# A change to a kernel

A Trainium2 kernel in raw Bass. Each change is traced through the code before it is run; then its result is given, and at the end why.

## The inputs

From the reference program:

~~~python
kernel_name = 'mk_hybrid_d1_jaxref_r8_591ad9'
~~~

The reference program's inputs, by name, type and shape:

~~~text
L0_attn_a_hidden_states: float32 [8, 512, 128]
L0_attn_a_ln_weight: float32 [128]
L0_attn_a_ln_bias: float32 [128]
L0_attn_a_k_weight: float32 [512, 128]
L0_attn_a_q_weight: float32 [512, 128]
L0_attn_a_bias: float32 [128]
L0_attn_b_w_qkv: float32 [384, 128]
L0_attn_b_w_out: float32 [128, 128]
L0_ffn_gate_w: float32 [128, 8]
L0_ffn_gate_b: float32 [8]
L0_ffn_w1: float32 [8, 128, 512]
L0_ffn_b1: float32 [8, 512]
L0_ffn_w2: float32 [8, 512, 128]
L0_ffn_b2: float32 [8, 128]
L0_ffn_ws1: float32 [128, 512]
L0_ffn_bs1: float32 [512]
L0_ffn_ws2: float32 [512, 128]
L0_ffn_bs2: float32 [128]
~~~

## The kernel

This version passes the check below. Parts that the changes do not touch are left out, as marked.

~~~python
from contextlib import ExitStack
import numpy as np
import concourse.bass as bass
from concourse import mybir
ALU = mybir.AluOpType
ACT = mybir.ActivationFunctionType
F32 = mybir.dt.float32
F16 = mybir.dt.float16
BF16 = mybir.dt.bfloat16
U32 = mybir.dt.uint32
I32 = mybir.dt.int32
AX = mybir.AxisListType
RMAX = bass.bass_isa.ReduceOp.max
P = 128
LN_EPS = 1e-5
HEADS, HEAD_DIM = 16, 8
E = 8
TPG = 4
GT = TPG * P
HB = 4
X_SCALE = 1024.0
ROW = 2 * P + 4
AT_DEST, AT_GATE = 2 * P, 2 * P + 2
HALF_PI = float(np.pi / 2)
CLIP = float(np.float32(1.0 - 1e-6))
ROOT_MAX = float(1.0 / np.sqrt(1.0 - CLIP * CLIP))
GUARD = float((1e-12 * np.pi ** 9) ** 2)
# ... lines 28 to 33 stand in the diff
    engine.wait_ge(semaphore, value)
def settle(engine, passed):
    engine.sem_inc(passed, 1)
def steps(engine, count, unroll, parts, table=None):
    most = max(lag for lag, _ in parts)
    first = unroll * (1 + -(-max(0, most - 1) // unroll)) if unroll > 2 else 2 * -(-(most + 1) // 2)
    loops = max(0, (count - first) // unroll)
    def straight(s):
        for lag, part in parts:
            u = s - lag
            if 0 <= u < count:
                part(u, u // unroll, u % unroll, *(table(u, 1) if table else ()))
    if loops < 2:
        for s in range(count + most):
            straight(s)
        return
    for s in range(first):
        straight(s)
    with engine.Fori(0, loops) as i:
        known = {}
        for k in range(unroll):
            for lag, part in parts:
                c = (k - lag) % unroll
                h = i + (first + k - lag - c) // unroll
                if table and k - lag not in known:
                    known[k - lag] = table(i * unroll + (first + k - lag), 1)[0]
                part(h * unroll + c, h, c, *([known[k - lag]] if table else ()))
    for s in range(first + loops * unroll, count + most):
        straight(s)
def build(nc, x_in, ln_w, ln_b, k_w, q_w, a_bias, w_qkv, w_out, gate_w, gate_b,
          w1, b1, w2, b2, ws1, bs1, ws2, bs2, out):
    B, S, D = x_in.shape
    NG = B * S // GT
    NT = NG * TPG
    TOK = NT * P
    assert D == P and S == GT
    REGION = TOK + RU
    UNITS = (2 * TOK + E * (RU - 1)) // RU
    UNITS = -(-UNITS // 4) * 4
    SPARE = UNITS - 2 * TOK // RU
    HT = NT // 2
    PADS = E + SPARE
    NA = 2 * NG
    EARLY = 4
    WE = (E + 1) * HB * P
    routed = nc.dram_tensor("routed_rows", [E * REGION + SPARE * RU, ROW // 2], I32).ap()
    results = nc.dram_tensor("expert_results", [2 * TOK + PADS * RU, D], F32).ap()
    ctx = ExitStack()
    with ctx:
        def sb(name, shape, dt=F32):
            return ctx.enter_context(nc.sbuf_tensor(name, shape, dt))
        def sem(name):
            return ctx.enter_context(nc.semaphore(name))
        X = sb("X", [P, NT, D])
# ... lines 88 to 91 left out
        def carve(shape):
            n = int(np.prod(shape))
            ap = big[:, carved[0]:carved[0] + n]
            carved[0] += n
            names = "abcd"[:len(shape)]
            sizes = dict(zip(names, shape))
            return ap.rearrange(f"p ({' '.join(names)}) -> p {' '.join(names)}", **sizes)
# ... lines 99 to 113 left out
        onesb, before = sb("onesb", [P, P], BF16), sb("before", [P, P], BF16)
# ... lines 115 to 123 left out
        S1, S2, SG, SH = (scl[:, i:i + 1] for i in range(4))
        INV1, INV2, INVG, SB = (scl[:, i:i + 1] for i in range(4, 8))
# ... lines 126 to 136 left out
        SC, RR = sb("SC", [P, 4, 1024]), sb("RR", [P, 4, 1024])
# ... lines 138 to 141 left out
        HF = SC
# ... lines 143 to 147 left out
        HH = carve([2 * HB * GT // 2]).bitcast(F16).rearrange("p (r b t) -> p r b t", r=2, b=HB)
        HL = carve([2 * HB * GT // 2]).bitcast(F16).rearrange("p (r b t) -> p r b t", r=2, b=HB)
        HHF, HLF = HH.rearrange("p r b t -> p r (b t)"), HL.rearrange("p r b t -> p r (b t)")
        CBS, CT = carve([2, TPG, E + 1]), carve([2, TPG, P])[0:E + 1]
        SLQ = sb("SLQ", [P, 4, TPG, 2], U32)
# ... lines 153 to 155 left out
        IXF, SLF = sb("IXF", [P, NT, 2]), sb("SLF", [P, NT, 2])
# ... lines 157 to 161 left out
        UE, UR, UM = sb("UE", [P, UNITS]), sb("UR", [P, UNITS]), sb("UM", [P, UNITS])
        URI = sb("URI", [P, UNITS], I32)
        UW, UB = sb("UW", [P, UNITS], I32), sb("UB", [P, UNITS], I32)
        routing_at = carved[0]
        LG, MX = carve([NT, E]), carve([NT, 8])
        IX = carve([NT, 8]).bitcast(U32)
        OH, CB2, EX, PLACE = carve([2, HT, E]), carve([2, HT, E]), carve([E, HT]), carve([HT, E])
# ... lines 169 to 179 stand in the diff
        QF, KF = carve([2, GT]), carve([2, TPG, D])
        QP, KP = carve([2, GT]), carve([2, TPG, D])
        QM, KM = YSQ, RN
        VF = carve([2, TPG, D + 1])
        KVM = carve([2, D + HEADS])
        NRM, RNR = carve([2, TPG, HEADS]), carve([2, TPG, HEADS])
        OB2 = carve([2, TPG, D])
        OT = carve([2, GT])
        assert carved[0] <= NA * 1024, carved[0]
# ... lines 189 to 199 stand in the diff
                ("value", (0, 0), (0, 0), (per, per))]
        for layer in range(2):
            if layer:
                USES.append(("linear", (3 * per, 3 * per), (2 * per, 2 * per), (2 * per, 2 * per)))
            for half in "ab":
# ... lines 205 to 211 stand in the diff
        def used(ring, part, slot):
            n = 0
            for name, *rings in USES:
                if name == part:
                    return n
                n += rings["ABC".index(ring)][slot]
            raise ValueError(part)
        def read(ring, part, slot, n):
            return used(ring, part, slot) + n + 1
        names = """x_loaded kw_loaded small_loaded w1_loaded w2_loaded consts_made
# ... lines 222 to 225 left out
            s_ready u_ready r_ready
            at_ready sq_ready p3_ready s6_ready p9_ready o_ready ss_ready rx_ready
            xh_ready xl_ready xt_ready gate_ready route_step pm_ready counts_ready places_ready
            gap_ready th_ready routed_out_ready rows_ready
# ... lines 230 to 239 stand in the diff
        ROUTE_STEPS = 2 * HT + 14
# ... lines 241 to 251 stand in the diff
            at = (n + NA - CHUNKS + 1) % NA
            return big[:, at * 1024:(at + 1) * 1024]
        def weight_part(c):
            return slice(c % (CHUNKS // 2) * 2 * WE // CHUNKS, (c % (CHUNKS // 2) + 1) * 2 * WE // CHUNKS)
# ... lines 256 to 258 left out
        def table_values(engine_type, table, stride):
            def values(u, n):
                _, found = nc.values_load_multi_w_load_instructions(
                    table[0:1, bass.ds(u, n)], [engine_type], min_val=0, max_val=(E - 1) * stride,
# ... lines 263 to 267 left out
        def _(sp):
            grouped = X[:].rearrange("p (g t) d -> p g t d", t=TPG)
            for half in range(2):
                mine = slice(half * NG // 2, (half + 1) * NG // 2)
                sp.dma_start(grouped[:, mine, :, :], x_view[:, mine, :, :]).then_inc(s["x_loaded"], 16)
            sp.dma_start(KW[:], k_w.rearrange("(b p) d -> p b d", p=P)).then_inc(s["kw_loaded"], 16)
# ... lines 274 to 280 left out
            for dst, src in small:
                sp.dma_start(dst, src).then_inc(s["small_loaded"], 16)
# ... lines 283 to 285 left out
            sp.dma_start(w1_stage[:, E * HB * P:WE], ws1).then_inc(s["w1_loaded"], 16)
            sp.dma_start(w2_stage[:, 0:E * HB * P].rearrange("p (e h d) -> p e h d", e=E, h=HB),
                         w2.rearrange("e (h p) d -> p e h d", p=P)).then_inc(s["w2_loaded"], 16)
            sp.dma_start(w2_stage[:, E * HB * P:WE].rearrange("p (h d) -> p h d", h=HB),
                         ws2.rearrange("(h p) d -> p h d", p=P)).then_inc(s["w2_loaded"], 16)
            for layer in range(2):
                sp.wait_ge(s["table_ready"], layer + 1)
                sp.wait_ge(s["pads_made"], 2)
                for e in range(E):
                    row = sp.value_load(PADI[0:1, e:e + 1], min_val=0, max_val=E * REGION - RU)
                    sp.dma_start(routed[bass.ds(row, RU), :].rearrange("(r p) n -> p r n", p=P),
                                 pad_rows[:, e, :, :].bitcast(I32)).then_inc(s["pads_stored"], 16)
                if layer == 0:
                    for t in range(SPARE):
                        r0 = E * REGION + t * RU
                        sp.dma_start(routed[r0:r0 + RU, :].rearrange("(r p) n -> p r n", p=P),
                                     pad_rows[:, E + t, :, :].bitcast(I32)).then_inc(s["pads_stored"], 16)
                sp.wait_ge(s["pads_stored"], 16 * (E * (layer + 1) + SPARE))
# ... lines 304 to 311 stand in the diff
                    sp.dma_start_transpose(XT2[:, k, :, :], unit[:, 0:2 * P]).then_inc(xt_turned[k], 16)
# ... lines 313 to 321 stand in the diff
                                 results_view[:, bass.ds(g, 1), :]).then_inc(yg_loaded[k], 16)
                steps(sp, NG, 4, [(0, load_results)])
            def store(g, h, k):
                sp.wait_ge(s["x_moe"], NG + 1 + g)
                sp.dma_start(out_view[:, bass.ds(g, 1), :, :],
                             grouped[:, bass.ds(g, 1), :, :]).then_inc(s["stored"], 16)
            steps(sp, NG, 2, [(0, store)])
            sp.wait_ge(s["stored"], 16 * NG)
        @block.gpsimd
        def _(pool):
            made = [0]
            def const(ins):
                made[0] += 1
                ins.then_inc(s["consts_made"], 1)
# ... lines 336 to 368 left out
            pool.wait_ge(s["k_squares"], HB)
            pool.tensor_scalar(kss[:], kss[:], 1e-24, None, ALU.max).then_inc(s["k_prepared"], 1)
            pool.wait_ge(s["k_prepared"], 1)
            power(krs[:], kss[:], HB).then_inc(s["k_rs"], 1)
# ... lines 373 to 386 left out
            def x_scale(n, h, k):
# ... lines 388 to 391 left out
                wait(pool, c_read[slot], used("C", "value", slot) + h)
# ... lines 393 to 401 left out
            pool.iota(pad_rows[:, :, :, AT_DEST:AT_GATE].bitcast(I32),
                      pattern=[[RU, PADS], [P, RS_TILES], [0, 1]], base=2 * TOK,
                      channel_multiplier=1).then_inc(s["pads_made"], 1)
            for layer in range(2):
                if layer:
                    pool.wait_ge(s["x_moe"], 1)
                    pool.memset(VF[:, :, :, D:D + 1], 1.0).then_inc(s["ones_made"], 1)
                def scatter(g, h, slot):
                    pool.wait_ge(s["rows_ready"], 4 * (layer * NG + g + 1))
                    settle(pool, s["pool_passed"])
                    for t in range(TPG):
                        for c in range(2):
                            pool.indirect_dma_start(
                                routed, bass.IndirectOffsetOnAxis(ap=SLQ[:, slot, t, c:c + 1], axis=0),
                                XHL[:, slot, t, c, :].bitcast(I32), None).then_inc(scattered[slot], 16)
# ... lines 417 to 430 stand in the diff
                act.wait_ge(s["var_ready"], n)
                act.activation(EST[:], VA[:], ACT.Abs_reciprocal_sqrt).then_inc(s["root_ready"], 1)
            act.wait_ge(s["kw_loaded"], 16)
            for b in range(HB):
                act.activation(junk[:, b, :], KW[:, b, :], ACT.Square,
                               accum_out=kss[:, b:b + 1]).then_inc(s["k_squares"], 1)
            def query_affine(g, h, k):
# ... lines 438 to 440 left out
                act.activation(YSQ[:, k, :], PBk[k][:], ACT.Square, scale=LNW[:],
                               bias=LNB[:]).then_inc(s["ysq_a"], 1)
                act.activation(QT[:, bass.ds(g * GT, GT)], PBk[k][:], ACT.Identity, scale=LNW[:],
                               bias=LNB[:]).then_inc(b_read[k], 1)
            def query_norm(g, h, k):
                act.wait_ge(s["norm_a"], g + 1)
                wait(act, s["qt_a"], g - 1)
                act.activation(RN[:, k, :], PC[k][:], ACT.Abs_reciprocal_sqrt,
                               bias=tiny[:]).then_inc(c_read[k], 1)
# ... lines 450 to 453 left out
            def score_square(n, h, k):
# ... lines 455 to 457 left out
                act.activation(SC[:, k, :], PA[k % 2][:], ACT.Square).then_inc(s["u_ready"], 1)
# ... lines 459 to 465 left out
            def angle(n, h, k):
                wait(act, s["p9_ready"], n - 3)
                act.activation(RR[:, k, :], z_slot(n), ACT.Arctan).then_inc(s["at_ready"], 1)
            def angle_square(n, h, k):
                act.wait_ge(s["at_ready"], n + 1)
                act.activation(SC[:, k, :], RR[:, k, :], ACT.Square, bias=halfpi[:]).then_inc(s["sq_ready"], 1)
            def sixth(n, h, k):
                act.wait_ge(s["p3_ready"], n + 1)
                act.activation(SC[:, k, :], RR[:, k, :], ACT.Square).then_inc(s["s6_ready"], 1)
# ... lines 475 to 484 left out
            act.wait_ge(s["k_squares"], HB)
# ... lines 486 to 492 left out
            for layer in range(2):
                if layer:
                    root(roots(2))
                    def lin_exp(g, h, k):
# ... lines 497 to 503 left out
                        act.activation(VF[:, k, :, 0:D], kv[:, :, D:2 * D], ACT.Copy).then_inc(a_read[k], 1)
                        act.wait_ge(s["l_q_ready"], g + 1)
                        wait(act, s["l_qf"], g - 1)
                        act.activation(QM[:, k, :], PC[k][:], ACT.Exp).then_inc(s["l_qe"], 1)
                        act.activation(QP[:, k, :], PC[k][:], ACT.Relu).then_inc(c_read[k], 1)
                    def lin_turn_out(g, h, k):
                        act.wait_ge(s["l_ot"], g + 1)
                        wait(act, s["l_fin"], g - 1)
                        act.activation(OT[:, k, :], PA[k][:, 0:GT], ACT.Copy).then_inc(a_read[k], 1)
                    def lin_turn_x(g, h, k):
                        act.wait_ge(s["l_xt"], g + 1)
                        wait(act, s["l_q_ready"], g - 1)
                        act.activation(XTF[:, k, :], PBk[k][:], ACT.Copy).then_inc(b_read[k], 1)
# ... lines 517 to 523 left out
                def turn(g, h, k, half):
                    n = layer * NG + g
                    act.wait_ge(s["xt_ready"], n + 1)
                    act.activation(XT[:, bass.ds(g, 1), :, :].rearrange("p a c t -> p (a c t)"),
                                   PBk[k][:].bitcast(F16), ACT.Copy).then_inc(b_read[k], 1)
                def shared_gelu(n, h, k, early=False):
# ... lines 530 to 534 left out
                    for b in range(2):
                        col = E * HB + 2 * (k % 2) + b
                        ins = act.activation(HF[:, k, b * GT:(b + 1) * GT], PA[k % 2][:, b * GT:(b + 1) * GT],
                                             ACT.Gelu, scale=INV1, bias=B1T[:, col:col + 1])
                    ins.then_inc(a_read[k % 2], 1)
                root(roots(1 + 2 * layer))
                wait(act, s["hl_ready"], layer * NA)
                wait(act, s["rhl_ready"], layer * UNITS)
# ... lines 543 to 554 left out
                def gates_slot(n, h, k):
# ... lines 556 to 559 left out
                    act.activation(CBS[:, slot, :, :], CB[:, bass.ds(g * TPG, TPG), :],
                                   ACT.Copy).then_inc(s["cbs_ready"], 1)
                def turn_gates(n, h, k):
# ... lines 563 to 567 left out
                    act.activation(CT[:, slot, :, :].rearrange("p t c -> p (t c)"),
                                   PBk[slot][0:E + 1, :], ACT.Copy).then_inc(b_read[slot], 1)
                act.wait_ge(s["routed_out_ready"], 2 * (layer + 1))
                steps(act, NA, 4, [(0, gates_slot), (0, shared_gelu), (1, turn_gates)])
# ... lines 572 to 586 stand in the diff
            pe.wait_ge(s["consts_made"], CONSTS)
            pe.wait_ge(s["k_normed"], HB)
            for b in range(HB):
                last = pe.transpose(PBk[0][:, b * P:(b + 1) * P], KW[:, b, :], ident[:])
            last.then_inc(s["setup_t"], 1)
            pe.wait_ge(s["small_loaded"], 16 * 12)
            for b in range(3):
                pe.transpose(PBk[1][:, b * P:(b + 1) * P], WQKV[:, b, :], ident[:])
            pe.transpose(PBk[1][:, 3 * P:4 * P], WO[:], ident[:]).then_inc(s["setup_t"], 1)
            nb = (E + 1) * HB
            pe.transpose(PC[0][:, 0:nb], B1R[:], ident[0:nb, 0:nb]).then_inc(s["setup_t"], 1)
            def query_turn(g, h, k):
                pe.wait_ge(s["xn_done"], TPG * (g + 1))
                wait(pe, b_read[k], used("B", "query", k) + h)
                for t in range(TPG):
                    last = pe.transpose(PBk[k][:, t * P:(t + 1) * P], XN[:, k, t, :], ident[:])
                last.then_inc(s["yt_a"], 1)
            def query_sum(g, h, k):
                pe.wait_ge(s["ysq_a"], g + 1)
                wait(pe, c_read[k], used("C", "query", k) + h)
                pe.matmul(PC[k][:], onesf[:], YSQ[:, k, :]).then_inc(s["norm_a"], 1)
            steps(pe, NG, 2, [(1, query_sum), (0, query_turn)])
            def score(n, h, k):
                wait(pe, s["qt_a"], 2 * h + k // 2 + 1)
                wait(pe, a_read[k % 2], used("A", "score", k % 2) + 2 * h + k // 2)
# ... lines 612 to 619 left out
            def value(n, h, k):
# ... lines 621 to 624 left out
                wait(pe, c_read[slot], used("C", "value", slot) + h)
# ... lines 626 to 631 left out
            for layer in range(2):
                if layer:
                    part = "linear"
                    def lin_kv(g, h, k):
                        pe.wait_ge(b_read[k], read("B", part, k, 2 * h))
                        wait(pe, a_read[k], used("A", part, k) + 3 * h)
# ... lines 638 to 641 left out
                    def lin_q(g, h, k):
                        wait(pe, c_read[k], used("C", part, k) + 2 * h)
                        pe.matmul(PC[k][:], WQKVT[:, 0:D], XTF[:, k, :]).then_inc(s["l_q_ready"], 1)
                    def lin_state(g, h, k):
                        pe.wait_ge(s["l_kf"], g + 1)
                        pe.wait_ge(a_read[k], read("A", part, k, 3 * h))
                        wait(pe, b_read[k], used("B", part, k) + 2 * h + 1)
# ... lines 649 to 652 left out
                    def lin_out(g, h, k):
                        pe.wait_ge(b_read[k], read("B", part, k, 2 * h + 1))
                        pe.wait_ge(s["l_qf"], g + 1)
                        wait(pe, a_read[k], used("A", part, k) + 3 * h + 1)
# ... lines 657 to 660 left out
                    def lin_turn_out(g, h, k):
                        pe.wait_ge(a_read[k], read("A", part, k, 3 * h + 1))
# ... lines 663 to 665 left out
                    def lin_turn_x(g, h, k):
                        pe.wait_ge(s["xn_done"], 2 * NT + TPG * (g + 1))
                        wait(pe, b_read[k], used("B", part, k) + 2 * h)
# ... lines 669 to 671 left out
                    def lin_project(g, h, k):
                        pe.wait_ge(a_read[k], read("A", part, k, 3 * h + 2))
                        wait(pe, c_read[k], used("C", part, k) + 2 * h + 1)
# ... lines 675 to 680 left out
                def turn(g, h, k, half):
                    gp, n = f"gate{layer}{half}", layer * NG + g
                    pe.wait_ge(s["xl_ready"], n + 1)
                    wait(pe, b_read[k], used("B", gp, k) + h)
# ... lines 685 to 692 left out
                def gate(g, h, k, half):
                    gp = f"gate{layer}{half}"
                    pe.wait_ge(b_read[k], read("B", gp, k, h))
                    wait(pe, c_read[k], used("C", gp, k) + h)
# ... lines 697 to 702 left out
                sp_ = f"shared{layer}"
                def shared_up(n, h, k, early=False):
# ... lines 705 to 707 left out
                    wait(pe, a_read[k % 2], used("A", sp_, k % 2) + 2 * h + k // 2)
# ... lines 709 to 720 left out
                for half in range(2):
# ... lines 722 to 726 left out
                    for ring, weights, done in ((0, onesb, "counts_ready"), (1, before, "places_ready")):
                        wait(pe, c_read[ring], used("C", f"route{layer}{'ab'[half]}", ring))
                        pe.matmul(PC[ring][:, 0:HT * E], weights[:], pm).then_inc(s[done], 1)
                def gate_turn(n, h, k):
# ... lines 731 to 734 left out
                    wait(pe, b_read[slot], used("B", sp_, slot) + h)
# ... lines 736 to 738 left out
                def shared_down(n, h, k):
# ... lines 740 to 743 left out
                    wait(pe, c_read[slot], used("C", sp_, slot) + h)
                    pe.wait_ge(b_read[slot], read("B", sp_, slot, h))
                    for t in range(TPG):
                        o = PC[slot][:, t * D:(t + 1) * D]
                        for b in range(HB):
                            c = (E * HB + b) * P
                            hh, hl = HH[:, slot, b, t * P:(t + 1) * P], HL[:, slot, b, t * P:(t + 1) * P]
                            pe.matmul(o, hh, W2H[:, c:c + P], start=(b == 0), stop=False)
                            pe.matmul(o, hh, W2L[:, c:c + P], start=False, stop=False)
                            pe.matmul(o, hl, W2H[:, c:c + P], start=False, stop=False)
# ... lines 754 to 767 stand in the diff
                    last.then_inc(s["rh_ready"], 1)
# ... lines 769 to 788 stand in the diff
            xg = lambda g: bass.ds(g * TPG, TPG)
            def tile_rows(t):
                return X[:, bass.ds(t, 1), :].rearrange("p a d -> p (a d)")
            def bn(norm, g):
                for t in range(TPG):
                    dve.bn_stats(BN[:, bass.ds(g * TPG + t, 1), :].rearrange("p a n -> p (a n)"),
                                 tile_rows(g * TPG + t)).then_inc(s["bn_done"], 1)
            stat_steps = [0]
            def statistics(norm):
                dve.wait_ge(s["bn_done"], NT * (norm + 1))
                wait(dve, s["xn_done"], NT * norm)
                def step(ins):
                    stat_steps[0] += 1
                    ins.then_inc(s["stat_step"], 1)
# ... lines 803 to 837 left out
            def query(g, h, k):
                dve.wait_ge(c_read[k], read("C", "query", k, h))
# ... lines 840 to 847 left out
            dve.tensor_copy(KT[:], PBk[0][:]).then_inc(b_read[0], 1)
            dve.wait_ge(s["setup_t"], 2)
            dve.tensor_copy(WOT[:], PBk[1][:, 3 * P:4 * P]).then_inc(s["wot_copied"], 1)
            dve.tensor_copy(WQKVT[:], PBk[1][:, 0:3 * P]).then_inc(b_read[1], 1)
            dve.wait_ge(s["setup_t"], 3)
            dve.tensor_copy(B1T[:], PC[0][:, 0:(E + 1) * HB]).then_inc(c_read[0], 1)
# ... lines 854 to 869 left out
            dve.wait_ge(c_read[0], 1)
# ... lines 871 to 874 left out
            def scale(ins):
                made[0] += 1
                ins.then_inc(s["scales_made"], 1)
# ... lines 878 to 901 left out
            def tangent(n, h, k):
# ... lines 903 to 905 left out
                dve.scalar_tensor_tensor(z_slot(n), SC[:, k, :], ROOT_MAX, PA[k % 2][:], ALU.min,
                                         ALU.mult).then_inc(a_read[k % 2], 1)
# ... lines 908 to 917 left out
            def ninth(n, h, k):
# ... lines 919 to 921 left out
                dve.tensor_tensor(PB[:, slot, 2 * (k % 2):2 * (k % 2) + 2, :].rearrange("p b t -> p (b t)"),
                                  RR[:, k, :], SC[:, k, :], ALU.mult).then_inc(s["p9_ready"], 1)
            def add_values(n, h, k):
# ... lines 925 to 929 left out
                for t in range(TPG):
                    row = X[:, bass.ds(g * TPG + t, 1), :].rearrange("p a d -> p (a d)")
                    last = dve.scalar_tensor_tensor(row, PC[slot][:, t * D:(t + 1) * D],
                                                    RX[:, slot, t:t + 1], row, ALU.mult, ALU.add)
                last.then_inc(c_read[slot], 1)
                dve.wait_ge(c_read[slot], read("C", "value", slot, h))
                settle(dve, s["dve_passed"])
                bn(1, g)
# ... lines 938 to 944 stand in the diff
                        dve.wait_ge(c_read[k], read("C", "linear", k, 2 * h + 1))
                        settle(dve, s["dve_passed"])
                        bn(3, g)
                    def lin_normalise(g, h, k):
# ... lines 949 to 951 left out
                    def lin_elu(g, h, k):
# ... lines 953 to 957 left out
                        dve.wait_ge(c_read[k], read("C", "linear", k, 2 * h))
# ... lines 959 to 961 left out
                    def lin_mask(g, h, k):
# ... lines 963 to 966 left out
                        dve.tensor_scalar(KVM[:, k, D:D + HEADS], mask[:, D:D + HEADS],
                                          PBk[k][:, D:D + 1], None, ALU.mult).then_inc(b_read[k], 1)
                    def lin_divide(g, h, k):
# ... lines 970 to 977 left out
                        dve.tensor_tensor(OB2[:, k, :, :].rearrange("p t (n e) -> p t n e", n=HEADS),
                                          o[:, :, 0:D].rearrange("p t (n e) -> p t n e", n=HEADS),
                                          RNR[:, k, :, :].unsqueeze(3).to_broadcast([P, TPG, HEADS, HEAD_DIM]),
                                          ALU.mult).then_inc(a_read[k], 1)
                    def lin_add(g, h, k):
                        dve.wait_ge(s["l_fin"], g + 1)
                        dve.tensor_tensor(X[:, xg(g), :], PC[k][:].rearrange("p (t d) -> p t d", t=TPG),
                                          X[:, xg(g), :], ALU.add).then_inc(c_read[k], 1)
# ... lines 986 to 999 left out
                def logits(g, h, k, half):
                    n = layer * NG + g
                    dve.wait_ge(s["gate_ready"], n + 1)
                    dve.scalar_tensor_tensor(
                        LG[:, xg(g), :], PC[k][:, 0:TPG * E].rearrange("p (t e) -> p t e", t=TPG), INVG,
                        GB[:].unsqueeze(1).to_broadcast([P, TPG, E]), ALU.mult, ALU.add).then_inc(c_read[k], 1)
                def routing(half):
# ... lines 1007 to 1010 left out
                    def step(*several):
                        for ins in several:
                            n[0] += 1
                            ins.then_inc(s["route_step"], 1)
# ... lines 1015 to 1017 left out
                    for k in range(2):
                        dve.wait_ge(c_read[k], read("C", f"gate{layer}{letter}", k, per // 2 - 1))
# ... lines 1020 to 1039 left out
                    dve.tensor_tensor(PADF[:], EX[:, :, HT - 1], tiles[:, :, HT - 1],
                                      ALU.add).then_inc(c_read[0], 1)
                    dve.wait_ge(s["places_ready"], done)
                    dve.tensor_tensor(PLACE, PC[1][:, 0:HT * E].rearrange("p (t e) -> p t e", t=HT),
                                      EX.rearrange("p e t -> p t e"), ALU.add).then_inc(c_read[1], 1)
                    for k in range(2):
                        dve.wait_ge(c_read[k], read("C", rt, k, 0))
                    step(*[dve.tensor_tensor(SLT[:, c, :, :], PLACE, OH[:, c, :, :], ALU.mult)
                           for c in range(2)])
                    for c in range(2):
                        ins = dve.tensor_reduce(SLF[:, mine, c], SLT[:, c, :, :], AX.X, ALU.add)
                        if c == 0:
                            step(ins)
                    ins.then_inc(s["routed_out_ready"], 1)
                    assert n[0] == done * ROUTE_STEPS, n[0]
                    dve.wait_ge(s["routed_out_ready"], done)
                def rows(g):
# ... lines 1057 to 1066 left out
                def shared_split(n, h, k):
                    m, slot = layer * NA + n, k // 2
                    dve.wait_ge(a_read[k % 2], read("A", sp_, k % 2, 2 * h + k // 2))
# ... lines 1070 to 1073 left out
                    dve.tensor_scalar(HH[:, slot, b, :], hf, SH, None, ALU.mult).then_inc(s["hh_ready"], 1)
# ... lines 1075 to 1077 left out
                def shared_add(n, h, k):
# ... lines 1079 to 1082 left out
                    dve.scalar_tensor_tensor(X[:, xg(g), :], PC[slot][:].rearrange("p (t d) -> p t d", t=TPG),
                                             INV2, X[:, xg(g), :], ALU.mult, ALU.add).then_inc(c_read[slot], 1)
                def table():
                    n = [layer * TABLE_STEPS]
                    def step(ins):
                        n[0] += 1
                        ins.then_inc(s["table_step"], 1)
                        dve.wait_ge(s["table_step"], n[0])
                    one = slice(0, 1)
                    step(dve.tensor_tensor(CN[one], PADF[one], region_of[one], ALU.subtract))
# ... lines 1093 to 1100 stand in the diff
                    step(dve.tensor_tensor_scan(CUM[one], onesf[one, 0:E], NTF[one], 0.0, ALU.mult, ALU.add))
                    step(dve.tensor_scalar(JUMP[one], NTF[one], float(-RU), float(REGION), ALU.mult, ALU.add))
                    step(dve.memset(UE[one], 0.0))
                    step(dve.tensor_scalar(UR[one], unit_no[one], float(RU), None, ALU.mult))
# ... lines 1105 to 1110 left out
                    step(dve.tensor_scalar(UW[one], UE[one], float(E - 1), float(HB * P), ALU.min, ALU.mult))
                    step(dve.tensor_scalar(UB[one], UE[one], float(E - 1), float(HB), ALU.min, ALU.mult))
                    assert n[0] == (layer + 1) * TABLE_STEPS
                    dve.tensor_copy(URI[one], UR[one]).then_inc(s["table_ready"], 1)
                def later_rows(n, h, k):
                    if isinstance(n, int) and n in rows_at:
                        rows(rows_at[n])
# ... lines 1118 to 1122 left out
                steps(dve, NG // 2, 2, of_half(0, *gates))
                routing(0)
                rows(0)
                rows(1)
                steps(dve, NG // 2, 2, of_half(1, *gates))
                rows(2)
                rows(3)
                routing(1)
                rows(4)
# ... lines 1132 to 1163 stand in the diff
                    dve.wait_ge(c_read[k % 2], read("C", sp_, k % 2, 2 * h + k // 2))
                    x = X[:, xg(g), :]
                    y = YG[:, k, :].rearrange("p (t c d) -> p t c d", t=TPG, c=2)
                    dve.tensor_tensor(x, y[:, :, 0, :], x, ALU.add).then_inc(s["x_moe1"], 1)
                    dve.wait_ge(s["x_moe1"], n + 1)
                    dve.tensor_tensor(x, y[:, :, 1, :], x, ALU.add).then_inc(s["x_moe"], 1)
                if layer:
                    steps(dve, NG, 4, [(0, combine)])
                else:
                    def bn_combined(g, h, k):
                        dve.wait_ge(s["x_moe"], g + 1)
                        settle(dve, s["dve_passed"])
                        bn(2, g)
                    steps(dve, NG, 4, [(0, combine), (1, bn_combined)])
# ... lines 1178 to 1197 left out
~~~

## The check

Each version is built for the chip and then run in the instruction-level simulator with its race detector on. The run must end, and the outputs must be finite and agree with the reference within bounds. A version can fail by a data race, a semaphore race, a deadlock, NaN or inf, wrong values, a read of memory that it has not written, or a refusal by the build. The simulator fills memory that was never written with NaN and refuses most reads of bytes that still belong to an earlier tile.

## Change 1, to the kernel above

~~~diff
--- before.py
+++ after.py
@@ -28,6 +28,7 @@
 CHUNKS = 8
 RS_TILES = 2
 RU = RS_TILES * P
+RING = 6
 def wait(engine, semaphore, value):
     if isinstance(value, int) and value <= 0:
         return
@@ -169,11 +170,13 @@
         SLT = CB2
         assert carved[0] <= NA * 1024, carved[0]
         carved[0] = routing_at
-        XT2 = carve([4 * RU]).bitcast(F16).rearrange("p (u c t) -> p u c t", u=4, c=2)
-        TAIL = carve([4 * RS_TILES * (ROW - 2 * P) // 2]).bitcast(F16).rearrange("p (u r n) -> p u r n", u=4,
-                                                                                r=RS_TILES)
-        YT = carve([4, RS_TILES, D])
-        DG = sb("DG", [P, 4, RS_TILES, 2], U32)
+        XT2 = carve([RING * RU]).bitcast(F16).rearrange("p (u c t) -> p u c t", u=RING, c=2)
+        TAIL = carve([RING * RS_TILES * (ROW - 2 * P) // 2]).bitcast(F16).rearrange("p (u r n) -> p u r n", u=RING,
+                                                                                   r=RS_TILES)
+        YT = RR[:].rearrange("p k n -> p (k n)")[:, 0:RING * RU].rearrange("p (u r d) -> p u r d", u=RING, r=RS_TILES)
+        HH3 = HHF.rearrange("p r n -> p (r n)")[:, 0:3 * HB * RU].rearrange("p (u n) -> p u n", u=3)
+        HL3 = HLF.rearrange("p r n -> p (r n)")[:, 0:3 * HB * RU].rearrange("p (u n) -> p u n", u=3)
+        DG = sb("DG", [P, RING, RS_TILES, 2], U32)
         YG = RR
         assert carved[0] <= NA * 1024, carved[0]
         carved[0] = parts_at
@@ -189,11 +192,16 @@
         PA = [ctx.enter_context(nc.psum_tensor(f"PA{i}", [P, 1024], F32)) for i in range(2)]
         PBk = [ctx.enter_context(nc.psum_tensor(f"PB{i}", [P, 512], F32)) for i in range(2)]
         PC = [ctx.enter_context(nc.psum_tensor(f"PC{i}", [P, 512], F32)) for i in range(2)]
+        def up_out(k, b):
+            if k % 3 == 2:
+                return PBk[b // 2][:, b % 2 * RU:(b % 2 + 1) * RU]
+            return PA[k % 3][:, b * RU:(b + 1) * RU]
+        def down_out(k):
+            return PC[k % 3 // 2][:, k % 3 % 2 * RU:(k % 3 % 2 + 1) * RU]
         a_read = [sem(f"a_read{i}") for i in range(2)]
         b_read = [sem(f"b_read{i}") for i in range(2)]
         c_read = [sem(f"c_read{i}") for i in range(2)]
         per = NG // 2
-        half_units = UNITS // 2
         USES = [("setup", (0, 0), (1, 1), (1, 0)),
                 ("query", (0, 0), (per, per), (per, per)),
                 ("score", (NA // 2, NA // 2), (0, 0), (0, 0)),
@@ -205,7 +213,9 @@
                 USES += [(f"gate{layer}{half}", (0, 0), (per // 2,) * 2, (per // 2,) * 2),
                          (f"route{layer}{half}", (0, 0), (0, 0), (1, 1))]
             USES += [(f"shared{layer}", (NA // 2, NA // 2), (per, per), (per, per)),
-                     (f"routed{layer}", (half_units,) * 2, (0, 0), (half_units,) * 2)]
+                     (f"routed{layer}", (0, 0), (0, 0), (0, 0))]
+        def turns(layer, k):
+            return layer * (-(-(UNITS - k) // RING))
         def of_half(half, *parts):
             g0 = NG // 2 * half
             return [(lag, lambda g, h, k, part=part: part(g0 + g, h, k, "ab"[half])) for lag, part in parts]
@@ -230,10 +240,11 @@
             cbs_ready cbt_ready scattered0 scattered1 scattered2 scattered3
             h1_ready hh_ready hl_ready y_ready
             table_step table_ready pads_made pads_stored
-            xt_turned0 xt_turned1 xt_turned2 xt_turned3 tail_loaded0 tail_loaded1 tail_loaded2
-            tail_loaded3 rh_ready rhh_ready
-            rhl_ready ro_ready dst_ready result_stored0 result_stored1 result_stored2
-            result_stored3 yg_loaded0 yg_loaded1 yg_loaded2 yg_loaded3 x_moe1 x_moe
+            xt_turned0 xt_turned1 xt_turned2 xt_turned3 xt_turned4 xt_turned5
+            tail_loaded0 tail_loaded1 tail_loaded2 tail_loaded3 tail_loaded4 tail_loaded5
+            rh_ready gelu_done rhh_ready rhl_ready ro_ready dst_ready out_done
+            result_stored0 result_stored1 result_stored2 result_stored3 result_stored4 result_stored5
+            yg_loaded0 yg_loaded1 yg_loaded2 yg_loaded3 x_moe1 x_moe
             l_xt l_q_ready l_kv_ready l_qe l_ke l_qf l_kf l_vf
             l_state l_kvm l_out l_nrm l_rnr l_ot l_fin ones_made stored""".split()
         s = {n: sem(n) for n in names}
@@ -241,11 +252,11 @@
         CONSTS, SCALE_STEPS, TABLE_STEPS = 23, 10, 35
         def roots(norm):
             return norm + 2
-        xt_turned = [s[f"xt_turned{i}"] for i in range(4)]
-        tail_loaded = [s[f"tail_loaded{i}"] for i in range(4)]
+        xt_turned = [s[f"xt_turned{i}"] for i in range(RING)]
+        tail_loaded = [s[f"tail_loaded{i}"] for i in range(RING)]
         yg_loaded = [s[f"yg_loaded{i}"] for i in range(4)]
         scattered = [s[f"scattered{i}"] for i in range(4)]
-        result_stored = [s[f"result_stored{i}"] for i in range(4)]
+        result_stored = [s[f"result_stored{i}"] for i in range(RING)]
         def angles_done(engine, n, h, k):
             engine.wait_ge(a_read[k % 2], read("A", "score", k % 2, 2 * h + k // 2))
         def z_slot(n):
@@ -304,8 +315,8 @@
                 for k in range(4):
                     sp.wait_ge(scattered[k], 16 * 2 * TPG * (NG // 4) * (layer + 1))
                 def load_rows(u, h, k):
-                    wait(sp, s["rh_ready"], layer * UNITS + u - 3)
-                    wait(sp, s["dst_ready"], layer * UNITS + u - 3)
+                    wait(sp, s["rh_ready"], layer * UNITS + u - RING + 1)
+                    wait(sp, s["dst_ready"], layer * UNITS + u - RING + 1)
                     row = sp.value_load(URI[0:1, bass.ds(u, 1)], min_val=0,
                                         max_val=E * REGION + (SPARE - 1) * RU)
                     unit = routed[bass.ds(row, RU), :].bitcast(F16)
@@ -313,9 +324,9 @@
                     sp.dma_start(TAIL[:, k, :, :].bitcast(I32),
                                  routed[bass.ds(row, RU), P:ROW // 2].rearrange(
                                      "(r p) n -> p r n", p=P)).then_inc(tail_loaded[k], 16)
-                steps(sp, UNITS, 4, [(0, load_rows)])
-                for k in range(4):
-                    sp.wait_ge(result_stored[k], 16 * RS_TILES * (UNITS // 4) * (layer + 1))
+                steps(sp, UNITS, RING, [(0, load_rows)])
+                for k in range(RING):
+                    sp.wait_ge(result_stored[k], 16 * RS_TILES * turns(layer + 1, k))
                 def load_results(g, h, k):
                     wait(sp, s["x_moe"], layer * NG + g - 3)
                     sp.dma_start(YG[:, bass.ds(k, 1), :],
@@ -417,14 +428,13 @@
                 steps(pool, NG, 4, [(0, scatter)])
                 def store_results(u, h, k):
                     n = layer * UNITS + u
-                    pool.wait_ge(c_read[k % 2], read("C", f"routed{layer}", k % 2, 2 * h + k // 2))
-                    pool.wait_ge(s["dst_ready"], n + 1)
+                    pool.wait_ge(s["out_done"], n + 1)
                     settle(pool, s["pool_passed"])
                     for r in range(RS_TILES):
                         pool.indirect_dma_start(
                             results, bass.IndirectOffsetOnAxis(ap=DG[:, k, r, 0:1], axis=0),
                             YT[:, k, r, :], None).then_inc(result_stored[k], 16)
-                steps(pool, UNITS, 4, [(0, store_results)])
+                steps(pool, UNITS, RING, [(0, store_results)])
         @block.scalar
         def _(act):
             def root(n):
@@ -572,15 +582,15 @@
                 def routed_gelu(u, h, k, b1_at):
                     m = layer * UNITS + u
                     act.wait_ge(s["rh_ready"], m + 1)
-                    wait(act, s["rhl_ready"], m - 3)
+                    wait(act, s["rhl_ready"], m - 2)
                     settle(act, s["act_passed"])
                     for b in range(HB):
-                        ins = act.activation(HF[:, k, b * RU:(b + 1) * RU], PA[k % 2][:, b * RU:(b + 1) * RU],
+                        ins = act.activation(HF[:, k % 3, b * RU:(b + 1) * RU], up_out(k, b),
                                              ACT.Gelu, scale=INV1, bias=B1T[:, bass.ds(b1_at + b, 1)])
-                    ins.then_inc(a_read[k % 2], 1)
+                    ins.then_inc(s["gelu_done"], 1)
                 act.wait_ge(s["table_ready"], layer + 1)
                 act.wait_ge(s["hl_ready"], (layer + 1) * NA)
-                steps(act, UNITS, 4, [(0, routed_gelu)],
+                steps(act, UNITS, RING, [(0, routed_gelu)],
                       table_values(mybir.EngineType.Activation, UB, HB))
         @block.tensor
         def _(pe):
@@ -754,14 +764,14 @@
                         last = pe.matmul(o, CT[:, slot, t, :], B2A[:], start=False, stop=True)
                     last.then_inc(s["y_ready"], 1)
                 steps(pe, NA, 4, [(0, shared_up), (1, gate_turn), (2, shared_down)])
-                rp = f"routed{layer}"
                 def routed_up(u, h, k, w_at):
-                    pe.wait_ge(xt_turned[k], 16 * (layer * (UNITS // 4) + h + 1))
-                    wait(pe, a_read[k % 2], used("A", rp, k % 2) + 2 * h + k // 2)
+                    m = layer * UNITS + u
+                    pe.wait_ge(xt_turned[k], 16 * (turns(layer, k) + h + 1))
+                    wait(pe, s["gelu_done"], m - 2)
                     xh, xl = XT2[:, k, 0, :], XT2[:, k, 1, :]
                     for b in range(HB):
-                        o = PA[k % 2][:, b * RU:(b + 1) * RU]
-                        at = bass.ds(w_at + b * P, P)
+                        o = up_out(k, b)
+                        at = bass.ds(pe.snap(w_at + b * P), P)
                         pe.matmul(o, W1H[:, at], xh, start=True, stop=False)
                         pe.matmul(o, W1H[:, at], xl, start=False, stop=False)
                         last = pe.matmul(o, W1L[:, at], xh, start=False, stop=True)
@@ -769,20 +779,20 @@
                 def routed_down(u, h, k, w_at):
                     m = layer * UNITS + u
                     pe.wait_ge(s["rhl_ready"], m + 1)
-                    wait(pe, c_read[k % 2], used("C", rp, k % 2) + 2 * h + k // 2)
+                    wait(pe, s["out_done"], m - 2)
                     blocks = [bass.ds(pe.snap(w_at + b * P), P) for b in range(HB)]
                     for r in range(RS_TILES):
-                        o = PC[k % 2][:, r * D:(r + 1) * D]
+                        o = down_out(k)[:, r * D:(r + 1) * D]
                         for b in range(HB):
                             rows = slice(b * RU + r * P, b * RU + (r + 1) * P)
-                            hh, hl = HHF[:, k % 2, rows], HLF[:, k % 2, rows]
+                            hh, hl = HH3[:, k % 3, rows], HL3[:, k % 3, rows]
                             at = blocks[b]
                             pe.matmul(o, hh, W2H[:, at], start=(b == 0), stop=False)
                             pe.matmul(o, hl, W2H[:, at], start=False, stop=False)
                             last = pe.matmul(o, hh, W2L[:, at], start=False, stop=(b == HB - 1))
                     last.then_inc(s["ro_ready"], 1)
                 pe.wait_ge(s["table_ready"], layer + 1)
-                steps(pe, UNITS, 4, [(0, routed_up), (2, routed_down)],
+                steps(pe, UNITS, RING, [(0, routed_up), (3, routed_down)],
                       table_values(mybir.EngineType.PE, UW, HB * P))
         @block.vector
         def _(dve):
@@ -938,7 +948,7 @@
             steps(dve, NA, 4, [(3, ninth), (0, third), (7, add_values)])
             statistics(1)
             for layer in range(2):
-                sp_, rp = f"shared{layer}", f"routed{layer}"
+                sp_ = f"shared{layer}"
                 if layer:
                     part = "linear"
                     def lin_bn(g, h, k):
@@ -1093,8 +1103,8 @@
                     step(dve.tensor_scalar(CNI[one], CN[one], float(RU - 1), None, ALU.add))
                     if layer:
                         dve.wait_ge(s["pads_stored"], 16 * (E * layer + SPARE))
-                        for k in range(4):
-                            dve.wait_ge(result_stored[k], 16 * RS_TILES * (UNITS // 4) * layer)
+                        for k in range(RING):
+                            dve.wait_ge(result_stored[k], 16 * RS_TILES * turns(layer, k))
                     step(dve.tensor_copy(PADI[one], PADF[one]))
                     step(dve.tensor_scalar(NTI[one], CNI[one], RU.bit_length() - 1, None, ALU.logical_shift_right))
                     step(dve.tensor_copy(NTF[one], NTI[one]))
@@ -1132,32 +1142,31 @@
                 wait(dve, s["rhl_ready"], layer * UNITS)
                 steps(dve, NA, 4, [(3, shared_add), (0, later_rows), (0, shared_split), (0, later_table)])
                 def routed_dest(u, h, k):
-                    m = layer * UNITS + u
-                    dve.wait_ge(tail_loaded[k], 16 * (layer * (UNITS // 4) + h + 1))
-                    wait(dve, result_stored[k], 16 * RS_TILES * (layer * (UNITS // 4) + h))
+                    dve.wait_ge(tail_loaded[k], 16 * (turns(layer, k) + h + 1))
+                    wait(dve, result_stored[k], 16 * RS_TILES * (turns(layer, k) + h))
                     dve.tensor_copy(DG[:, k, :, :].rearrange("p r n -> p (r n)"),
                                     TAIL[:, k, :, :].bitcast(U32).rearrange("p r n -> p (r n)")).then_inc(
                                         s["dst_ready"], 1)
                 def routed_split(u, h, k):
                     m = layer * UNITS + u
-                    dve.wait_ge(a_read[k % 2], read("A", rp, k % 2, 2 * h + k // 2))
-                    wait(dve, s["ro_ready"], m - 1)
-                    dve.tensor_scalar(HHF[:, k % 2, 0:HB * RU], HF[:, k, 0:HB * RU], SH, None,
+                    dve.wait_ge(s["gelu_done"], m + 1)
+                    wait(dve, s["ro_ready"], m - 2)
+                    dve.tensor_scalar(HH3[:, k % 3, :], HF[:, k % 3, 0:HB * RU], SH, None,
                                       ALU.mult).then_inc(s["rhh_ready"], 1)
                     dve.wait_ge(s["rhh_ready"], m + 1)
-                    dve.scalar_tensor_tensor(HLF[:, k % 2, 0:HB * RU], HF[:, k, 0:HB * RU], SH, HHF[:, k % 2, 0:HB * RU],
+                    dve.scalar_tensor_tensor(HL3[:, k % 3, :], HF[:, k % 3, 0:HB * RU], SH, HH3[:, k % 3, :],
                                              ALU.mult, ALU.subtract).then_inc(s["rhl_ready"], 1)
                 def routed_out(u, h, k):
                     m = layer * UNITS + u
                     dve.wait_ge(s["ro_ready"], m + 1)
                     dve.wait_ge(s["dst_ready"], m + 1)
-                    wait(dve, result_stored[k], 16 * RS_TILES * (layer * (UNITS // 4) + h))
+                    wait(dve, result_stored[k], 16 * RS_TILES * (turns(layer, k) + h))
                     settle(dve, s["dve_passed"])
                     dve.scalar_tensor_tensor(YT[:, k, :, :],
-                                             PC[k % 2][:, 0:RU].rearrange("p (r d) -> p r d", r=RS_TILES), INV2,
+                                             down_out(k).rearrange("p (r d) -> p r d", r=RS_TILES), INV2,
                                              DG[:, k, :, 1:2].bitcast(F32).to_broadcast([P, RS_TILES, D]),
-                                             ALU.mult, ALU.mult).then_inc(c_read[k % 2], 1)
-                steps(dve, UNITS, 4, [(1, routed_dest), (1, routed_split), (2, routed_out)])
+                                             ALU.mult, ALU.mult).then_inc(s["out_done"], 1)
+                steps(dve, UNITS, RING, [(1, routed_dest), (1, routed_split), (3, routed_out)])
                 def combine(g, h, k):
                     n = layer * NG + g
                     dve.wait_ge(yg_loaded[k], 16 * (layer * NG // 4 + h + 1))
~~~

### Trace

1. Hunks in order:
   - `RING = 6` is added.
   - XT2 and TAIL grow to 6 slots. YT moves from `big` onto RR. HH3 and HL3 are three-slot views of HHF and HLF. DG gets 6 slots.
   - `up_out` and `down_out` map unit slots to PA, PBk and PC. `half_units` is removed.
   - The USES routed entry becomes zeros, and `turns` is new.
   - Semaphores are added: rings of 6, `gelu_done`, `out_done`.
   - SP `load_rows` uses distance 6, and its end waits cover 6 slots.
   - Pool `store_results` waits on `out_done`.
   - ACT `routed_gelu` uses HF[k % 3] and `up_out`.
   - PE `routed_up` and `routed_down` use the new outputs and waits, with lag 3.
   - DVE table waits, `routed_dest`, `routed_split` and `routed_out` are rewritten with lags 1, 1, 3.

2. Space and shapes. XT2 takes 6*256 = 1536 words, which is 3072 f16 = 6*2*256. TAIL takes 6*2*4/2 = 24 words, which is 48 f16. Before, XT2, TAIL and YT together took 1024+16+1024 = 2064 words; now the area takes 1560. HHF holds 2*2048 = 4096 f16 and HH3 takes 3*1024 = 3072. YT takes 1536 of RR's 4096 words. DG adds 32 bytes per partition. All fits.

3. Does `steps` hold at unroll 6, most 3? `first` = 6*(1+ceil(2/6)) = 12. For k=0, lag=3: c = 3, h = i + (12-3-3)/6 = i+1, so u = 6(i+1)+3 = 9 at i=0, equal to 12-3. The tail runs `straight` up to count+3. UNITS is a multiple of 4, not always of 6. With UNITS = 40, `turns(1, 0)` = ceil(40/6) = 7 and `turns(1, 4)` = ceil(36/6) = 6, which match the units u with u % 6 = k. Per-slot waits use h, so slot 0 of layer 1 starts at 16*(7+1). Consistent.

4. Slot reuse in SBUF.
   - `load_rows(6)` waits for rh_ready 1 and dst_ready 1, so unit 0's XT2 and TAIL have been read.
   - `routed_gelu(3)` waits for rhl_ready 1, so HF slot 0 is free.
   - `routed_split(3)` waits for ro_ready 1, so the matmuls on HH3 slot 0 are done.
   - `routed_dest(6)` and `routed_out(6)` wait for 16*2*1 on `result_stored[0]`.
   These waits close each ring.

5. Does YT on RR meet YG? SP waits for every `result_stored` of the layer before `load_results`, so the DMA reads of YT are finished first. In layer 1, `routed_out` follows layer 0's `combine` on DVE, which waited for each `yg_loaded`, and the linear phase and statistics stand between. The angle-phase reads of RR came before the last values were added to X. Lines 138 to 141, where other aliases might stand, are left out.

6. HH3 against the shared phase. HH3[1] lies in the second half of HH slot 0, and HH3[2] in slot 1. Units 0 to 2 have no positive ro_ready wait in layer 0. DVE has already run `shared_add` at lag 3 for all n, which is the consumer of `shared_down`'s output; its exact wait is in lines left out, but it must read PC after `y_ready`. That orders the HH reads.

7. PA and PBk at the start of layer 0. `routed_up(0)`, (1) and (2) wait for gelu_done at -2, -1, 0, so no wait is issued. PBk was last read by ACT `turn_gates`; PE `shared_down` has `pe.wait_ge(b_read[slot], ...)` for both slots. PA was last read by `shared_gelu`; the split follows it, and `shared_down` consumes the split (its wait is among lines left out). From unit 3, `wait(pe, s["gelu_done"], m - 2)` demands gelu of unit m-3. Slots 0, 1, 2 sit in PA[0], PA[1] and PBk[0]/PBk[1], which are disjoint banks. This side is sound.

8. PC banks in `down_out`. PC[i] is [P, 512] F32, exactly one 2 KiB bank.
   - k % 3 = 0: PC[0][:, 0:256].
   - k % 3 = 1: PC[0][:, 256:512].
   - k % 3 = 2: PC[1][:, 0:256].
   Units 0 and 1 therefore share PC[0]'s bank on all four quadrants. Before, adjacent units alternated PC[0] and PC[1].

9. Can PE write unit 1's half while DVE reads unit 0's? PE runs, at s=3, `routed_up(3)`, `routed_down(0)`; at s=4, `routed_up(4)`, `routed_down(1)`. DVE runs, at s=3, `routed_dest(2)`, `routed_split(2)`, `routed_out(0)`.
   - `routed_out(0)` needs ro_ready 1, then reads PC[0][:, 0:256].
   - `routed_up(4)` needs gelu_done 2, and gelu(1) does not depend on `routed_out(0)`.
   - `routed_down(1)` needs rhl_ready 2, raised by `routed_split(1)`, which precedes `routed_out(0)` on DVE. Its other wait is out_done at 1-2 = -1, so none.
   - `xt_turned[4]` for unit 4 needs no earlier output either: `load_rows(4)` has negative thresholds.
   No chain leads from `routed_out(0)` to `routed_down(1)`.

10. Unit m = 7 (slot 1), layer 0: `routed_down(7)` waits for out_done 5, i.e. units 0 to 4, and rhl_ready 8. `routed_out(6)` reads PC[0][:, 0:256] and is not covered; `routed_split(7)` at s=8 comes before `routed_out(6)` at s=9. The up stage before it, unit 10, needs gelu_done 8, also independent of out(6). The pair recurs every three units. In the other direction, unit 9 (slot 0) waits for out_done 7, units 0 to 6, while `routed_out(7)` may still be reading PC[0][:, 256:512]. That direction is open as well.

11. Do disjoint columns save it? The Trainium skill's PSUM page says that a TensorE write and a VectorE read on one bank and quadrant at once raise PSUM_COLLISION, even at disjoint columns of the bank, and asks for semaphore guarding by bank and quadrant. The 12 matmuls of `routed_up(4)` add time but no order.

12. Other candidates. `store_results` waits for out_done m+1, and `routed_out` itself waited for dst_ready, so DG and YT are ready. No cycle appears: up(u) needs gelu(u-3), gelu(u) needs split(u-3), split(u) needs down(u-3), and down(u) needs out(u-3), all at earlier steps. Only DVE raises `out_done` and only ACT raises `gelu_done`. Accumulation groups in PC[0] are issued one after another, so a later start clears bits only of finished groups and values stay right.

13. Weighing: rings, counts and aliases close on printed lines. The shared PC[0] bank between adjacent units stays unordered from the first routed units of layer 0 onward. The forecast is a race report for a PSUM bank conflict between PE `routed_down` and DVE `routed_out`, ahead of any value error.

Verdict before the run: it fails with a data race (chance of passing: 9 in 100).

### Result

The version failed with a data race.

~~~text
PsumBankConflict: PSUM bank conflict (core 0): DVE READ(PC0) and the earlier PE WRITE(PC0) both use PSUM bank 6, partitions 0-31, and nothing orders them: the earlier instruction is PE instruction #1038 and engine DVE is only synchronized with PE instructions through #1021.
Prior Instruction I-5278 :  PE Matmult out=[dt.float32@PC0_set+256:[[512, 128], [1, 128]]] in=[dt.float16@W2H_set:R[PE_tmp_5275][[4608, 128], [1, 128]], dt.float16@big_set+22016:[[32768, 128], [1, 128]]] start_tensor_calc=False stop_tensor_calc=False tile_size=(128, 128) tile_position=(0, 0) 
Current Instruction I-11988 : DVE TensorScalarPtr out=[dt.float32@RR_set:[[4096, 128], [1, 256]]] in=[dt.float32@PC0_set:[[512, 128], [1, 256]], dt.float32@scl_set+5:[[12, 128], [1, 1]], dt.float32@DG_set+1:[[24, 128], [2, 2], [0, 128]]] op0=AluOpType.mult reverse0=False op1=AluOpType.mult reverse1=False apply_transpose=False is_tensor_scalar_addr=False is_scalar_tensor_tensor=True is_tensor_tensor_scan=False negate_second_output=False  update:S[out_done]++1
~~~

## Trying a fix

Steps 8 and 9 found it: PE instruction #1038 writes `PC0_set+256` in bank 6 for an adjacent unit, while DVE, synchronized only through PE #1021, reads `PC0_set`. A repair alternates `PC[0]` and `PC[1]` and makes `routed_down` await the output two units back.

~~~diff
--- before.py
+++ after.py
@@ -198,5 +198,5 @@
             return PA[k % 3][:, b * RU:(b + 1) * RU]
         def down_out(k):
-            return PC[k % 3 // 2][:, k % 3 % 2 * RU:(k % 3 % 2 + 1) * RU]
+            return PC[k % 2][:, 0:RU]
         a_read = [sem(f"a_read{i}") for i in range(2)]
         b_read = [sem(f"b_read{i}") for i in range(2)]
@@ -780,5 +780,5 @@
                     m = layer * UNITS + u
                     pe.wait_ge(s["rhl_ready"], m + 1)
-                    wait(pe, s["out_done"], m - 2)
+                    wait(pe, s["out_done"], m - 1)
                     blocks = [bass.ds(pe.snap(w_at + b * P), P) for b in range(HB)]
                     for r in range(RS_TILES):
~~~

Unit m now shares its bank only with units of its own parity, and `out_done` at m - 1 covers unit m-2. The slot count 6 is even, so parity survives the ring. DVE reaches `routed_out(m-2)` two steps before `routed_out(m)`, needing only earlier PE work, so no cycle appears. The up stage keeps three outputs and no space is added. The remaining risk is an alias of RR in left-out lines, which the first message may have hidden. Chance of passing: 84 in 100.

The patched version passed the check.

The run confirms that `PC[k % 2]` with `out_done` at m - 1 clears the report in the simulator; the patched version was not run on a chip. The patch cures the fault: the wait asks for the last read of the same bank and no later one. It gives up the three-deep down output, now two-deep, while the up stage keeps three. The two hunks were not tried apart, but the printed waits show that neither is enough alone: with the bank hunk alone, `out_done` at m - 2 leaves the read of unit m-2 open, and with the wait hunk alone, units 0 and 1 still share `PC[0]`.

## Why change 1 failed

The rule is the message's and also the Trainium skill's PSUM page: a TensorE write and a VectorE read in one bank and quadrant collide even at disjoint columns, with error 1004 and mostly wrong reads. A run on a chip in which the two accesses overlap meets that error. Before the change, adjacent units alternated `PC[k % 2]`, and the `c_read` wait in `routed_down` covered the earlier reads of the same bank.

The trace in hindsight. The forecast was right. Step 9 decided it, and steps 8 and 11 supply the shared bank and the rule. Step 10's opposite direction, `routed_down(9)` against `routed_out(7)`, is not named by the message and was not run to a report, but the printed waits leave it open too. Steps 5, 6 and 7 rested partly on left-out lines (further aliases of RR, the waits of `shared_add` and `shared_down`). The patched version keeps those aliases and waits and passed, which settles the doubts for the simulator only.

To carry over. When a ring of PSUM outputs is repacked so that neighbouring units share one 2 KiB bank in the same 32-partition quadrants, check that each matmul group is ordered after every pending read of that bank and quadrant by another engine, not only after the reads of its own columns.
